# A change to a kernel

A Trainium2 kernel in raw Bass. Each change is traced through the code before it is run; then its result is given, and at the end why.

## The kernel

This version passes the check below. Parts that the changes do not touch are left out, as marked.

~~~python
from contextlib import ExitStack
from itertools import count
import concourse.bass as bass
from concourse import mybir
F32 = mybir.dt.float32
F32R = mybir.dt.float32r
U32 = mybir.dt.uint32
ALU = mybir.AluOpType
ACT = mybir.ActivationFunctionType
AX_X = mybir.AxisListType.X
P = 128
EPS = 1e-5
def pixart_block_moe(nc, t_in, out):
    x_d, cond_d, ctx_d = t_in["x"], t_in["cond_1024"], t_in["ctx_1024"]
    B, S, D = x_d.shape
    assert D == P and ctx_d.shape[1] == S == 64
    INNER = t_in["L0_xcond_attn1_wq"].shape[1]
    DH = 64
    H = INNER // DH
    HG = 8
    HH = HG // 2
    DFF = t_in["L0_xcond_ff_w2"].shape[0]
    FT = DFF // P
    E, F2, _ = t_in["L0_ffn_w1"].shape
    F = F2 // 2
    CT = 512
    NT = CT // P
    NC = B * S // CT
# ... lines 29 to 49 left out
    WS = 2 * F + 3 * P
# ... lines 51 to 54 left out
    with ctx:
        def sem(name):
            return ctx.enter_context(nc.semaphore(name))
        def sb(name, shape, dt=F32, where=ctx):
            return where.enter_context(nc.sbuf_tensor(name, shape, dt))
        ident = sb("ident", [P, P])
# ... lines 61 to 99 left out
        hr = tb_hr[:, 0:CT]
        tb3 = sb("tb3", [1, 4, TMX])
        n1 = CT * (GROUPS[0][1] - GROUPS[0][0]) // P
        tb1 = tb_hr[0:1, 0:E * n1].rearrange("p (e n) -> p e n", e=E)
# ... lines 104 to 116 stand in the diff
            b_o = sa("b_o", [P, 2, D])
            b_1 = sa("b_1", [P, 2 * FT])
            b_2 = sa("b_2", [P, 1])
            with ExitStack() as working:
# ... lines 121 to 138 stand in the diff
                st = sw("st", [P, NT, 6])
                lv = [sw(f"lv{k}", [P, 8 if k else 12, NT]) for k in range(4)]
                rt_o = sw("rt_o", [P, NT, E])
                mx = sw("mx", [P, 2, HG])
                sm = sw("sm", [P, NT, HG])
# ... lines 144 to 157 stand in the diff
                condT = sg("condT", [P, B])
                emb = sg("emb", [B, 3, 2 * D])
                ones = sg("ones", [1, P])
        with ExitStack() as phase_b:
# ... lines 162 to 168 stand in the diff
            wt = sbb("wt", [P, 2, 2 * F])
            wd = sbb("wd", [P, 2, 3 * P])
            ux = sbb("ux", [P, 2, 3 * P])
            yo = sbb("yo", [P, TB, D])
            tg = sbb("tg", [P, TB], U32)
# ... lines 174 to 180 stand in the diff
        ld_m, ld_n = sem("ld_m"), sem("ld_n")
        ld_b = sem("ld_b")
        su_pe, su_act, su_dve = sem("su_pe"), sem("su_act"), sem("su_dve")
        emb_w = sem("emb_w")
        ld_x, ld_c, ld_xa, ld_xn, ld_y1 = sem("ld_x"), sem("ld_c"), sem("ld_xa"), sem("ld_xn"), sem("ld_y1")
# ... lines 186 to 193 stand in the diff
        backf = sem("backf")
        y1_done, y2_done, u_done, x1_done = sem("y1_done"), sem("y2_done"), sem("u_done"), sem("x1_done")
# ... lines 196 to 203 left out
        ff_done, gel, glu, glu_hi, glu_lo = sem("ff_done"), sem("gel"), sem("glu"), sem("glu_hi"), sem("glu_lo")
# ... lines 205 to 228 left out
        def mm3(ps, w, m, first=True, last=True, add=False):
            for n, (i, j) in enumerate([(1, 0), (0, 1), (0, 0)]):
                mm = nc.tensor.matmul(ps, w(i), m(j), start=(first and n == 0), stop=(last and n == 2))
            return mm
        def f32(ap):
            return ap.bitcast(F32)
        FK = [(k, min(P, F - k * P)) for k in range(3)]
        assert sum(w for k, w in FK) == F
        WEf = WE[:].rearrange("p e f -> p (e f)")
        SR = [psum[i] for i in range(4)]
# ... lines 239 to 249 stand in the diff
            return SR[n % 4] if n < N1 else [psum[i] for i in (0, 1, 2, 4)][(n - N1) % 4]
        t_of = {t: n for n, t in enumerate(tiles)}
# ... lines 252 to 276 left out
        def ok(c):
            return not isinstance(c, int) or 0 <= c < NC
        def first(c):
            return isinstance(c, int) and c == 0
        def c_last(c):
            return isinstance(c, int) and c == NC - 1
        def live(i, u):
            return ok(i) if u < 2 else ok(i - 1)
        def before(i, u):
            return (i, u - 1) if u else (i - 1, 3)
        def after(i, u):
            return (i, u + 1) if u < 3 else (i + 1, 0)
        def seq(i, u):
            if first(i):
                return u
            if isinstance(i, int) and i == NC:
                return 4 * NC - 4 + u
            return 4 * i - 2 + u
# ... lines 295 to 299 left out
            for i in range(NC - 1, NC + 3):
                body(i)
# ... lines 302 to 321 stand in the diff
                  ((None, 3, "place", pl_out),))
        def place_at(c):
            return (1, 2) if isinstance(c, int) and c > NC - 3 else (4, 5)
        def misc_free(i, u):
            return [(done, i - lag + 1) for _, lag, _, done in STAGES[u] if ok(i - lag)]
# ... lines 327 to 338 left out
        def _(sp):
            sp.dma_start(rawc[:], cond_d).then_inc(ld_n, 16)
            def load_norm(n, done):
                sp.dma_start(rawn[:, n, :], t_in[f"L0_xcond_norm{n + 1}_w"]).then_inc(done, 16)
                sp.dma_start(brow[:, n, :], t_in[f"L0_xcond_norm{n + 1}_b"].unsqueeze(0)).then_inc(done, 16)
            def store_emb(lo, hi):
                last = t_of[("E", hi - 1)]
                sp.wait_ge(su_act, last + 1)
                sp.wait_ge(su_dve, last + 1)
                sp.dma_start(emb_s[:, lo * 2 * D:hi * 2 * D], emb[:, lo:hi, :].rearrange("p n k -> p (n k)")).then_inc(emb_w, 16)
            load_norm(0, ld_n)
            sp.dma_start(x_in[:], x_v[0]).then_inc(ld_x, 16)
# ... lines 351 to 357 stand in the diff
            load_attention(0)
            for n in (1, 2):
# ... lines 360 to 364 left out
            sp.dma_start(raw1[:], t_in["L0_xcond_ff_w1"]).then_inc(ld_m, 16)
            sp.dma_start(raw2[:], t_in["L0_xcond_ff_w2"].rearrange("(t p) n -> p t n", p=P)).then_inc(ld_m, 16)
            sp.dma_start(rawr[:], t_in["L0_ffn_wqkv"]).then_inc(ld_m, 16)
            for a in range(2):
                sp.dma_start(b_o[:, a, :], t_in[f"L0_xcond_attn{a + 1}_bo"].partition_broadcast(P)).then_inc(ld_b, 16)
            sp.dma_start(b_1[:], t_in["L0_xcond_ff_b1"].rearrange("(t p) -> p t", p=P), allow_slow_non_contiguous=True).then_inc(ld_b, 16)
            sp.dma_start(b_2[:], t_in["L0_xcond_ff_b2"].unsqueeze(1)).then_inc(ld_b, 16)
# ... lines 372 to 381 left out
            def load_experts(lo, hi):
                for e in range(lo, hi):
# ... lines 384 to 386 left out
                    sp.dma_start(raw_1[:, r, 0:5, :], t_in["L0_ffn_w1"][e, 0:5 * P, :].rearrange("(j p) n -> p j n", p=P)).then_inc(ld_e[r], 16)
                    sp.dma_start(raw_1[0:2 * F - 5 * P, r, 5, :], t_in["L0_ffn_w1"][e, 5 * P:2 * F, :]).then_inc(ld_e[r], 16)
                    sp.dma_start(raw_2[:, r, :], t_in["L0_ffn_w2"][e]).then_inc(ld_e[r], 16)
# ... lines 390 to 544 left out
        def _(pe):
            pe.wait_ge(consts, 3)
            pe.wait_ge(identity, 2)
            def setup(lo, hi):
                for n, tile in enumerate(tiles):
                    if lo <= n < hi:
                        setup_tile(n, tile)
            def setup_tile(n, tile):
                ps = setup_bank(n)
                if n >= 4:
                    pe.wait_ge(su_dve, n - 3)
                if tile[0] == "T":
                    _, a, k, g = tile
# ... lines 558 to 572 stand in the diff
                elif tile[0] == "C":
                    pe.wait_ge(ld_n, 48)
                    mm = nc.tensor.transpose(ps[:, 0:B], rawc[:], ident[:])
                else:
                    pe.wait_ge(su_dve, t_of[("C",)] + 1)
# ... lines 578 to 580 left out
                    mm = nc.tensor.matmul(ps[:, 0:2 * D], ones[:], brow[:, tile[1], :], start=False, stop=True)
                mm.then_inc(su_pe, 1)
            def wait(w):
                pe.wait_ge(*w)
            def keys(i, u, h, bank):
                a, g = divmod(u, 2)
                if a == 0:
                    pe.wait_ge(hx_lo[0], i + 1)
                else:
# ... lines 590 to 638 stand in the diff
                    mm = nc.tensor.transpose(bank[:, k * P:(k + 1) * P], src(k), ident[:])
                mm.then_inc(done, 1)
# ... lines 641 to 646 left out
            def glu_up(c, f):
# ... lines 648 to 651 left out
                elif c_last(c):
                    pe.wait_ge(glu, n - 1)
                elif not (isinstance(n, int) and n < 1):
                    pe.wait_ge(glu, n)
                for bank, col in zip(glu_banks(c, f), (f * P, DFF + f * P)):
                    mm = mm3(bank[:], lambda k: W1[:, k, col:col + P], lambda k: h3[:, k, :])
                mm.then_inc(ff_done, 1)
            def glu_down(c, f):
                pe.wait_ge(glu_lo, FT * c + f + 1)
                mm3(psF[:], lambda k: W2[:, k, f, :], lambda k: glu_buffers(c, f)[1][:, k, :], first=f == 0, last=f == FT - 1).then_inc(f2_done, 1)
            def router(c):
                for t in range(NT):
                    mm = nc.tensor.matmul(psM[:, t * 3 * E:(t + 1) * 3 * E], hr[:, t * P:(t + 1) * P], WR[:], start=True, stop=True)
                mm.then_inc(rm_done, 1)
            def place(c):
                bank = psM
# ... lines 668 to 675 left out
                nc.tensor.matmul(bank[:, 0:NT * E], allone[:], mc[:].rearrange("p t e -> p (t e)"), start=False, stop=True).then_inc(pl_done, 1)
# ... lines 677 to 681 left out
            def expert_turn(e):
# ... lines 683 to 687 left out
                bank = expert_bank(e, 0)
                for j in range(4):
                    mm = nc.tensor.transpose(bank[:, j * P:(j + 1) * P], raw_1[:, r, j, :], ident[:])
                mm.then_inc(eu_pe, 1)
                bank = expert_bank(e, 1)
                nc.tensor.transpose(bank[:, 0:P], raw_1[:, r, 4, :], ident[:])
                nc.tensor.transpose(bank[:, P:P + 64], raw_1[0:64, r, 5, :], ident[0:64, 0:64])
                mm = nc.tensor.transpose(bank[:, P + 64:2 * P + 64], raw_2[:, r, 0:P], ident[:])
                mm.then_inc(eu_pe, 1)
                bank = expert_bank(e, 2)
                nc.tensor.transpose(bank[:, 0:P], raw_2[:, r, P:2 * P], ident[:])
                mm = nc.tensor.transpose(bank[0:F - 2 * P, P:2 * P], raw_2[:, r, 2 * P:F], ident[:])
# ... lines 700 to 706 left out
            def up(n, r):
                b = r % 2
                used = None if isinstance(n, int) and n < 2 else n - 2
                if isinstance(n, int) and n - GLU_TILE in (0, 1):
                    pe.wait_ge(glu, FT * NC - 1 + n - GLU_TILE)
# ... lines 712 to 720 left out
            def half_up(bank, r, at):
                for k, w in FK:
                    mm = nc.tensor.matmul(bank[0:w, k * P:(k + 1) * P], wt[:, r % 2, at + k * P:at + k * P + w], xT[:, r % 2, :], start=True, stop=True)
                mm.then_inc(up_pe, 1)
            def down(n, r):
# ... lines 726 to 729 left out
                for k, w in FK:
                    mm = nc.tensor.matmul(bY[:, 0:D], ux[0:w, r % 2, k * P:(k + 1) * P], wd[0:w, r % 2, k * P:(k + 1) * P],
                                          start=k == 0, stop=k == 2)
                mm.then_inc(y_pe, 1)
# ... lines 734 to 750 left out
            def slot(i, u):
                here, last, then = live(i, u), live(*before(i, u)), live(*after(i, u))
# ... lines 753 to 772 stand in the diff
                    bank = banks[j % len(banks)]
# ... lines 774 to 783 stand in the diff
                        pe.wait_ge(f2_out, i - 2)
                    if kind == "v":
                        values(i, u, x, bank)
# ... lines 787 to 794 stand in the diff
                            wait(w)
# ... lines 796 to 806 left out
                for h in range(HG):
# ... lines 808 to 822 left out
                    if u == 2 and h == 3 and ok(i - 2) and not c_last(i - 2):
                        if here:
                            pe.wait_ge(sub_done, 4 * seq(i, u) + 4)
# ... lines 826 to 834 left out
                    if glu_here and h in (1, 3, 5):
                        if here and h == 1:
                            pe.wait_ge(sub_done, 4 * seq(i, u) + 4)
# ... lines 838 to 840 left out
                    if u == 3 and ok(i - 3) and h == place_at(i - 3)[0]:
                        for w in misc_free(li, lu):
                            wait(w)
                        place(i - 3)
                    fill(i, u, h)
                    if at_glu(i, u, h):
# ... lines 847 to 865 stand in the diff
            tiles_pe(START[2] - 1, last=True)
        @block.scalar
        def _(act):
            def copy(o, i):
                return nc.scalar.activation(o, i, ACT.Copy)
            def setup(lo, hi):
                for n, tile in enumerate(tiles):
                    if lo <= n < hi:
                        setup_copy(n, tile)
            def setup_copy(n, tile):
                ps = setup_bank(n)
                act.wait_ge(su_pe, n + 1)
                if tile[0] == "T":
                    _, a, k, g = tile
                    op = copy(wT[a][k][:, 4 * g:4 * g + 2, :].rearrange("p a b -> p (a b)"), ps[:, 0:2 * P])
# ... lines 881 to 889 stand in the diff
                    op = copy(condT[:, 0:B // 2], ps[:, 0:B // 2])
                else:
                    op = copy(emb[:, tile[1], D:2 * D], ps[:, D:2 * D])
                op.then_inc(su_act, 1)
# ... lines 894 to 906 stand in the diff
            def ln_hi(c, k):
                act.wait_ge(hx[k], c + 1)
                if k != 2:
                    copy(hr if k == 3 else hf[k][:], ln_bank(c, k)[:]).then_inc(hx_hi[k], 1)
                if k in (0, 2):
                    copy((hk if k == 0 else h3)[:, 0, :], ln_bank(c, k)[:]).then_inc(hx_hi[k], 1)
            def glu_act(c, f):
# ... lines 914 to 922 left out
                nc.scalar.activation(glu_buffers(c, f)[0], glu_banks(c, f)[1][:], ACT.Gelu, bias=b_1[:, FT + f:FT + f + 1]).then_inc(gel, 1)
            def glu_split(c, f):
                n = FT * c + f
                act.wait_ge(glu, n + 1)
                if not (isinstance(n, int) and n < 1):
                    act.wait_ge(f2_done, n - 1 if c_last(c) and f else n)
                gate, halves = glu_buffers(c, f)
                copy(halves[:, 0, :], gate).then_inc(glu_hi, 1)
# ... lines 931 to 936 left out
            def out_glu(c):
                act.wait_ge(f2_done, FT * c + FT)
                if not first(c):
                    act.wait_ge(rt_done, c)
                nc.scalar.activation(oT[:], psF[:], ACT.Identity, bias=b_2[:, 0:1]).then_inc(f2_out, 1)
            def mix_out(c):
                act.wait_ge(rm_done, c + 1)
                copy(oT[:, 0:NT * 3 * E], psM[:, 0:NT * 3 * E]).then_inc(mix_cp, 1)
# ... lines 945 to 973 left out
            def copy_a(n, r):
                if not (isinstance(n, int) and n < 2):
                    act.wait_ge(up_pe, 2 * n - 3)
                copy(wt[:, r % 2, 0:F], WEf[:, bass.ds(place_of(r), F)]).then_inc(wa_cp, 1)
# ... lines 978 to 996 left out
            def fill(i, u, h):
                for n in tiles_at(i, u, h):
                    if n == 0:
                        act.wait_ge(tb_done, 1)
                        act.wait_ge(eu_act, 3 * E)
                        act.wait_ge(o_done[1], NC)
# ... lines 1003 to 1006 left out
            def tiles_act(d, last=False):
                for r in range(TB):
                    step_act(TB * d + r, r, d if r >= 1 else d - 1, last and r == TB - 1)
            def slot(i, u):
# ... lines 1011 to 1025 stand in the diff
                             (0, 3, router_exp), (8, -1, lambda c: ln_hi(c, 0))),
                         3: ((3, 3, gate_exp),)}[u]
                for h in range(HG + 1):
# ... lines 1029 to 1038 left out
                    if h < HG and then:
                        keys_hi(*after(i, u), h, bank_of(i, u, "k", h))
# ... lines 1041 to 1052 stand in the diff
            act.wait_ge(ld_b, 64)
            rounds(act, lambda i: [slot(i, u) for u in range(4)])
# ... lines 1055 to 1062 left out
        def _(dve):
# ... lines 1064 to 1067 left out
            def setup(lo, hi):
                for n, tile in enumerate(tiles):
                    if lo <= n < hi:
                        setup_rest(n, tile)
            def setup_rest(n, tile):
                ps = setup_bank(n)
                dve.wait_ge(su_act, n + 1)
# ... lines 1075 to 1084 stand in the diff
                    op = tensor(lo, ps[:].rearrange("p (a b) -> p a b", a=4), f32(hi), ALU.subtract)
                elif tile[0] == "R":
                    op = nc.vector.tensor_copy(WR[:, 2 * E:], ps[:, 2 * E:3 * E])
                elif tile[0] == "C":
                    op = nc.vector.tensor_copy(condT[:, B // 2:], ps[:, B // 2:B])
                else:
                    op = nc.vector.tensor_scalar(emb[:, tile[1], 0:D], ps[:, 0:D], 1.0, None, ALU.add)
                op.then_inc(su_dve, 1)
            def heads(ap):
                return ap.rearrange("p (h k) -> p h k", h=HG)
# ... lines 1095 to 1113 stand in the diff
                    nc.vector.bn_stats(s[:, t, :], src[:, t, :]).then_inc(stat[k], 1)
                dve.wait_ge(stat[k], z + 4)
                me, M2e, mo, M2o = s[:, :, 1], s[:, :, 2], s[:, :, 4], s[:, :, 5]
                tensor(v[:, 0, :], me, mo, ALU.add).then_inc(stat[k], 1)
                tensor(v[:, 1, :], me, mo, ALU.subtract).then_inc(stat[k], 1)
# ... lines 1119 to 1141 left out
            def ln1_mod(c):
# ... lines 1143 to 1150 left out
                tensor(h1[:], h1[:], mod[:, :, D:2 * D], ALU.add).then_inc(mods[0], 1)
# ... lines 1152 to 1248 left out
            def place_out(c):
                bank = psM
# ... lines 1251 to 1353 left out
            def fill(i, u, h):
                for n in tiles_at(i, u, h):
                    if n == 0:
                        dve.wait_ge(tb_done, 1)
                        dve.wait_ge(eu_act, 3 * E)
                        dve.wait_ge(o_done[1], NC)
# ... lines 1360 to 1363 left out
            def no_pause():
                pass
# ... lines 1366 to 1371 stand in the diff
                    if here:
                        peak(i, u, p)
# ... lines 1374 to 1387 left out
                if isinstance(i, int) and (i, u) == (NC, 0):
                    table_a(0, no_pause)
                    table_b(0, no_pause)
                    table_c(0, no_pause)
# ... lines 1392 to 1401 stand in the diff
                    if u == 3 and ok(i - 2) and not c_last(i - 2) and h in (3, 5, 7):
                        glu_mul(i - 2, h // 2)
                    if u == 3 and ok(i - 2) and not c_last(i - 2) and h in (4, 6, 8):
# ... lines 1405 to 1407 left out
                            stage(i - lag)
                    fill(i, u, h)
# ... lines 1410 to 1421 stand in the diff
            tensor(W2[:, 1], raw2[:], f32(W2[:, 0]), ALU.subtract).then_inc(su_dve, 1)
            rounds(dve, lambda i: [slot(i, u) for u in range(4)])
# ... lines 1424 to 1455 left out
        def _(pool):
            nc.gpsimd.memset(ident[:], 0.0).then_inc(identity, 1)
# ... lines 1458 to 1471 left out
            def number(dst, pattern, start, by):
                n = [count for _, count in pattern]
                size = int(n[0] * (n[1] if len(n) > 1 else 1))
                src = iot[:, 0:size] if len(n) == 1 else iot[:, 0:size].rearrange("p (a b) -> p a b", a=n[0])
# ... lines 1476 to 1589 left out
            def slot(i, u):
                here = live(i, u)
# ... lines 1592 to 1597 left out
                for h in range(HG + 1):
                    if h < NT and here:
                        prob(i, u, h)
                    for at, lag, stage in hooks:
                        if at == h and ok(i - lag):
# ... lines 1603 to 1608 stand in the diff
            ln1_rstd(0)
# ... lines 1610 to 1629 left out
def kernel(**inputs):
# ... lines 1631 to 1635 left out
    arrays, t_in = {}, {}
    for name in _INS:
        a = _np.ascontiguousarray(inputs[name])
        arrays[f"in_{name}_dram"] = a
        t_in[name] = nc.dram_tensor(f"in_{name}_dram", a.shape, _mybir.dt.from_np(a.dtype), kind="ExternalInput").ap()
# ... lines 1641 to 1644 left out
~~~

## The check

Each version is built for the chip and then run in the instruction-level simulator with its race detector on. The run must end, and the outputs must be finite and agree with the reference within bounds. A version can fail by a data race, a semaphore race, a deadlock, NaN or inf, wrong values, a read of memory that it has not written, or a refusal by the build. The simulator fills memory that was never written with NaN and refuses most reads of bytes that still belong to an earlier tile.

## Change 1, to the kernel above

~~~diff
--- before.py
+++ after.py
@@ -104,13 +104,13 @@
         with ExitStack() as phase_a:
             def sa(name, shape, dt=F32):
                 return sb(name, shape, dt, phase_a)
-            M0, V0 = sa("M0", [P, 2, H, D], F32R), sa("V0", [P, 2, H, D], F32R)
+            M0, WV0, WO0 = sa("M0", [P, 2, H, D], F32R), sa("WV0", [P, 2, INNER], F32R), sa("WO0", [P, H // 2, D])
             hk = sa("hk", [P, 2, CT], F32R)
             hf0 = sa("hf0", [P, CT])
             x_in = sa("x_in", [P, NT, D])
             h1 = sa("h1", [P, NT, D])
-            M1, V1 = sa("M1", [P, 2, H, D], F32R), sa("V1", [P, 2, H, D], F32R)
-            Mw, Vw = [M0, M1], [V0, V1]
+            M1, WV1, WO1 = sa("M1", [P, 2, H, D], F32R), sa("WV1", [P, 2, INNER], F32R), sa("WO1", [P, H // 2, D])
+            Mw, WV, WO = [M0, M1], [WV0, WV1], [WO0, WO1]
             W1 = sa("W1", [P, 2, 2 * DFF], F32R)
             W2 = sa("W2", [P, 2, FT, D], F32R)
             WR = sa("WR", [P, 3 * E])
@@ -121,18 +121,19 @@
                 def sw(name, shape, dt=F32):
                     return sb(name, shape, dt, working)
                 kp = sw("kp", [P, HG, CT])
-                vp = sw("vp", [P, 2 * NT, CT])
+                vp = sw("vp", [P, NT, CT])
+                os = sw("os", [P, HH, CT])
                 pr = sw("pr", [P, NT, CT])
                 pt = sw("pt", [P, NT, CT])
                 hf = [hf0, sw("hf1", [P, CT])]
                 cT = sw("cT", [P, 2, CT], F32R)
                 c_in = sw("c_in", [P, NT, D])
-                mod = sw("mod", [P, NT, 2 * D])
                 h3 = sw("h3", [P, 2, CT], F32R)
                 tmp = sw("tmp", [P, NT, D])
                 res = sw("res", [P, NT, D])
                 y1r = sw("y1r", [P, NT, D])
                 y2r = sw("y2r", [P, NT, D])
+                mod = sw("mod", [P, NT, 2 * D])
                 gl = sw("gl", [P, 2, CT], F32R)
                 oT = sw("oT", [P, CT])
                 htm = sw("htm", [P, NT, D])
@@ -144,14 +145,15 @@
             with ExitStack() as staging:
                 def sg(name, shape, dt=F32):
                     return sb(name, shape, dt, staging)
-                raw, rawo = [], []
-                for a in range(2):
-                    raw.append([sg(f"raw{a}{k}", [P, INNER]) for k in range(3)])
-                    rawo.append(sg(f"rawo{a}", [P, H // 2, D]))
+                raw, wT = [[], []], [[], []]
+                raw[0] += [sg("raw00", [P, INNER]), sg("raw01", [P, INNER])]
+                wT[0] += [sg("wT00", [P, H // 2, P]), sg("wT01", [P, H // 2, P])]
+                raw[0].append(sg("raw02", [P, INNER]))
+                raw[1] += [sg(f"raw1{k}", [P, INNER]) for k in range(3)]
+                wT[1] += [sg(f"wT1{k}", [P, H // 2, P]) for k in range(2)]
                 raw1 = sg("raw1", [P, 2 * DFF])
                 raw2 = sg("raw2", [P, FT, D])
                 rawr = sg("rawr", [3 * E, D])
-                wT = [[sg(f"wT{a}{k}", [P, H // 2, P]) for k in range(3)] for a in range(2)]
                 rawn = sg("rawn", [P, 3, 2 * D])
                 brow = sg("brow", [1, 3, 2 * D])
                 rawc = sg("rawc", [B, D])
@@ -162,7 +164,7 @@
             def sbb(name, shape, dt=F32):
                 return sb(name, shape, dt, phase_b)
             WE = sbb("WE", [P, E, WS])
-            skip = sbb("skip", [P, 8 * H * D + 3 * CT + 2 * NT * D - E * WS + 4 * DFF + 2 * FT * D + 2 * D + 64 + 32])
+            skip = sbb("skip", [P, 5 * H * D + 4 * INNER + 3 * CT + 2 * NT * D - E * WS + 4 * DFF + 2 * FT * D + 2 * D + 64 + 32])
             xr = sbb("xr", [P, TB, RW])
             xT = sbb("xT", [P, 2, P])
             sl = sbb("sl", [P, 2, 3 * P])
@@ -174,7 +176,8 @@
             cb = [[sbb(f"cb{q}{k}", [P, NT * D]) for k in range(3)] for q in range(4)]
         psum = [ctx.enter_context(nc.psum_tensor(f"ps{i}", [P, CT], F32)) for i in range(8)]
         psS, psM, psT, psF, psO = psum[0:2], psum[2], psum[3:6], psum[6], psum[7]
-        RINGS = ([psS[0], *psT, psF, psS[1]], [psS[0], *psT, psF, psS[1]], [psF, *psT], [psT[2], psT[0], psT[1]])
+        TURNED, WEIGHED, SCORED = [*psT, psS[0]], [*psT, psS[1]], [psS[0], *psT]
+        RINGS = ([*psT, *psS, psF], [*psT, *psS, psF], [*psT, psF], [*psT])
         FIRST_KEYS = [psum[5], psum[6], psum[3]]
         consts, identity = sem("consts"), sem("identity")
         ld_w = [sem(f"ld_w{a}") for a in range(2)]
@@ -186,8 +189,10 @@
         ld_mod = [sem(f"ld_mod{n}") for n in range(3)]
         s_done, max_done, sub_done, exp_done = sem("s_done"), sem("max_done"), sem("sub_done"), sem("exp_done")
         sum_done, rec_done, prob_done = sem("sum_done"), sem("rec_done"), sem("prob_done")
-        T_done, pt_done = sem("T_done"), sem("pt_done")
-        v_done, vp_even, vp_odd = sem("v_done"), sem("vp_even"), sem("vp_odd")
+        T_done, pt_act, pt_dve = sem("T_done"), sem("pt_act"), sem("pt_dve")
+        wv_hi, wv_lo = sem("wv_hi"), sem("wv_lo")
+        v_done, vp_done = sem("v_done"), sem("vp_done")
+        w_done, os_done = sem("w_done"), sem("os_done")
         k_done, kp_done = sem("k_done"), sem("kp_done")
         o_done = [sem(f"o_done{a}") for a in range(2)]
         bias_done = [sem(f"bias_done{a}") for a in range(2)]
@@ -239,11 +244,10 @@
         tiles = [("C",), ("E", 0)]
         NE = len(tiles)
         def attention_tiles(a):
-            return ([("T", a, k, g) for k in range(3) for g in range(H // 8)]
-                    + [("M", a, g) for g in range(H // 4)] + [("V", a, g) for g in range(H // 4)])
+            return ([("T", a, k, g) for k in range(2) for g in range(H // 8)]
+                    + [("M", a, g) for g in range(H // 4)])
         tiles += attention_tiles(0)
         N1 = len(tiles)
-        NV = N1 - H // 4
         tiles += attention_tiles(1) + [("E", 1), ("E", 2), ("R",)]
         NSU = len(tiles)
         def setup_bank(n):
@@ -302,20 +306,21 @@
         def k_count(i, u, h):
             return HG * seq(i, u) + h + 1
         EARLY = 2
-        def v_count(i, u, s):
-            return 2 * NT * seq(i, u) + s + 1
+        def v_count(i, u, t):
+            return NT * seq(i, u) + t + 1
         def products(i, u):
-            return ([("v", s) for s in range(2 * NT)] if live(i, u) else []) + ([("k", h) for h in range(HG)] if live(*after(i, u)) else [])
+            return ([("v", t) for t in range(NT)] if live(i, u) else []) + ([("k", h) for h in range(HG)] if live(*after(i, u)) else [])
         def bank_of(i, u, kind, x):
             return RINGS[u][products(i, u).index((kind, x)) % len(RINGS[u])]
         def emptied(i, u, kind, x):
-            return [(vp_even, v_count(i, u, x)), (vp_odd, v_count(i, u, x))] if kind == "v" else [(kp_done, k_count(*after(i, u), x))]
+            return [(vp_done, v_count(i, u, x))] if kind == "v" else [(kp_done, k_count(*after(i, u), x))]
         def left_in(i, u, bank):
             made = [at for at in products(i, u) if bank_of(i, u, *at) is bank]
             return emptied(i, u, *made[-1]) if made else []
-        def half_of(s):
-            t, e = divmod(s, 2)
-            return t, slice(64 * e, 64 * e + 64)
+        def turned(i, u, p):
+            return (pt_dve if p % 2 else pt_act), 2 * seq(i, u) + p // 2 + 1
+        def weighed(i, u, j):
+            return os_done, HH * seq(i, u) + j + 1
         STAGES = (((2, 1, "ln2", hx_hi[1]), (4, 1, "context", cx_lo), (6, 3, "backf", x1_done)),
                   ((4, 3, "ln4", hx_hi[3]), (7, 3, "router", mix_cp)),
                   ((2, 2, "ln3", hx_lo[2]), (6, -1, "ln1", hx_lo[0])),
@@ -351,7 +356,7 @@
             def load_attention(a):
                 for k, n in enumerate(("wq", "wk", "wv")):
                     sp.dma_start(raw[a][k][:], t_in[f"L0_xcond_attn{a + 1}_{n}"]).then_inc(ld_w[a], 16)
-                sp.dma_start(rawo[a][:], t_in[f"L0_xcond_attn{a + 1}_wo"].rearrange("(t p) n -> p t n", p=P)).then_inc(ld_w[a], 16)
+                sp.dma_start(WO[a][:], t_in[f"L0_xcond_attn{a + 1}_wo"].rearrange("(t p) n -> p t n", p=P)).then_inc(ld_w[a], 16)
             def load_mod(c, n):
                 for s in range(2):
                     sp.dma_start(mod[64 * s:64 * s + 64], emb_v[c, n, s].partition_broadcast(64)).then_inc(ld_mod[n], 16)
@@ -558,15 +563,13 @@
                     pe.wait_ge(ld_w[a], 64)
                     for i in range(4):
                         mm = nc.tensor.transpose(ps[:, i * P:(i + 1) * P], raw[a][k][:, (4 * g + i) * P:(4 * g + i + 1) * P], ident[:])
-                elif tile[0] in "MV":
-                    kind, a, g = tile
-                    pe.wait_ge(su_dve, t_of[("T", a, 2, 1)] + 1)
+                elif tile[0] == "M":
+                    _, a, g = tile
+                    pe.wait_ge(su_dve, t_of[("T", a, 1, 1)] + 1)
                     for i in range(4):
                         h = 8 * (g // 2) + 2 * i + g % 2
                         lo = 64 * (h % 2)
-                        w = wT[a][1 if kind == "M" else 2][lo:lo + 64, h // 2, :]
-                        m = wT[a][0][lo:lo + 64, h // 2, :] if kind == "M" else rawo[a][lo:lo + 64, h // 2, :]
-                        mm = nc.tensor.matmul(ps[:, i * P:(i + 1) * P], w, m, start=True, stop=True)
+                        mm = nc.tensor.matmul(ps[:, i * P:(i + 1) * P], wT[a][1][lo:lo + 64, h // 2, :], wT[a][0][lo:lo + 64, h // 2, :], start=True, stop=True)
                 elif tile[0] == "R":
                     pe.wait_ge(ld_m, 112)
                     mm = nc.tensor.transpose(ps[:, 0:3 * E], rawr[:], ident[0:3 * E, 0:3 * E])
@@ -590,49 +593,65 @@
                     pe.wait_ge(cx_lo, i)
                 src = hk if a == 0 else cT
                 mm3(bank[:], lambda k: Mw[a][:, k, g * HG + h, :], lambda k: src[:, k, :]).then_inc(k_done, 1)
-            def values(i, u, s, bank):
+            def values(i, u, t, bank):
                 a, g = divmod(u, 2)
-                t, e = divmod(s, 2)
-                heads = slice(HG * g + HH * e, HG * g + HH * e + HH)
                 src = hk if a == 0 else cT
-                mm3(bank[:], lambda k: src[:, k, t * P:(t + 1) * P],
-                    lambda k: Vw[a][:, k, heads, :].rearrange("p h d -> p (h d)")).then_inc(v_done, 1)
+                mm3(bank[:], lambda k: src[:, k, t * P:(t + 1) * P], lambda k: WV[a][:, k, g * CT:(g + 1) * CT]).then_inc(v_done, 1)
+            def turn(i, u, p):
+                for w in left_in(i, u, TURNED[p]):
+                    wait(w)
+                pe.wait_ge(prob_done, 4 * seq(i, u) + p + 1)
+                for k in range(4):
+                    mm = nc.tensor.transpose(TURNED[p][:, k * P:(k + 1) * P], pr[:, p, k * P:(k + 1) * P], ident[:])
+                mm.then_inc(T_done, 1)
+            step = pe.alloc_register("step")
+            def weigh(i, u, pair):
+                j0, j1 = 2 * pair, 2 * pair + 1
+                if pair == 0:
+                    pe.wait_ge(vp_done, v_count(i, u, NT - 1))
+                    wait(turned(i, u, 0))
+                    wait(turned(i, u, 1))
+                else:
+                    for w in left_in(i, u, WEIGHED[3]):
+                        wait(w)
+                for t in range(NT):
+                    if pair == 0 and t > 1:
+                        wait(turned(i, u, t))
+                    if t == 0 or pair == 0 and t > 1:
+                        pe.reg_mov(step, t)
+                    for flip in range(2):
+                        for odd in range(2):
+                            for e, j in ((flip, j0), (1 - flip, j1)):
+                                keep = slice(64 * e, 64 * e + 64)
+                                h = 2 * j + odd
+                                g, c = divmod(h, HH)
+                                mm = nc.tensor.matmul(WEIGHED[j][64 * odd:64 * odd + 64, t * P + 64 * e:t * P + 64 * e + 64], vp[keep, t, 64 * h:64 * h + 64],
+                                                      pt[keep, t, c * P + 64 * g:c * P + 64 * g + 64], start=True, stop=True)
+                mm.then_inc(w_done, 1)
             def scores(i, u, p):
-                n = 4 * seq(i, u) + p
                 if p == 0:
                     pe.wait_ge(kp_done, k_count(i, u, HG - 1))
                     if u == 2:
                         pe.wait_ge(hx_hi[1], i)
-                if not (isinstance(n, int) and n < 2):
-                    pe.wait_ge(sub_done, n - 1)
+                elif live(*before(i, u)):
+                    wait(weighed(*before(i, u), p - 1))
+                bank = SCORED[p][:].rearrange("p (c s k) -> p c s k", c=HH, s=2)
                 for s in range(2):
                     cols = slice(p * P + 64 * s, p * P + 64 * s + 64)
-                    mm = nc.tensor.matmul(psS[p % 2][64 * s:64 * s + 64, :].rearrange("p (h k) -> p h k", h=HG),
-                                          hf[u // 2][:, cols], kp[:, :, cols], start=True, stop=True)
+                    for g in range(2):
+                        mm = nc.tensor.matmul(bank[64 * g:64 * g + 64, :, s, :], hf[u // 2][:, cols], kp[:, HH * g:HH * g + HH, cols], start=True, stop=True)
                 mm.then_inc(s_done, 1)
-            def turn(i, u, p):
-                n = 4 * seq(i, u) + p
-                for w in left_in(i, u, psT[p]) if p < 3 else [(pt_done, n - 2)]:
-                    wait(w)
-                pe.wait_ge(prob_done, n + 1)
-                for k in range(4):
-                    mm = nc.tensor.transpose(psT[p % 3][:, k * P:(k + 1) * P], pr[:, p, k * P:(k + 1) * P], ident[:])
-                mm.then_inc(T_done, 1)
-            def weigh(i, u, p):
-                n = 4 * seq(i, u) + p
+            def project(i, u, j):
                 a, g = divmod(u, 2)
-                if p == 0 and u == 0 and ok(i - 2):
+                if j == 0 and u == 0 and ok(i - 2):
                     pe.wait_ge(y2_done, i - 1)
-                if p == 0 and u == 2:
+                if j == 0 and u == 2:
                     pe.wait_ge(y1_done, i + 1 if ok(i) else NC)
-                pe.wait_ge(pt_done, n + 1)
-                pe.wait_ge(vp_even, v_count(i, u, 2 * p + 1))
-                pe.wait_ge(vp_odd, v_count(i, u, 2 * p + 1))
-                for m in range(4):
-                    for s in range(2):
-                        mm = nc.tensor.matmul(psO[64 * s:64 * s + 64, p * D:(p + 1) * D], pt[:, p, m * P + 64 * s:m * P + 64 * s + 64],
-                                              vp[:, 2 * p + s, m * D:(m + 1) * D], start=(g == 0 and p == 0 and m == 0), stop=(g == 1 and p == NT - 1 and m == 3))
-                if g == 1 and p == NT - 1:
+                wait(weighed(i, u, j))
+                for t in range(NT):
+                    mm = nc.tensor.matmul(psO[:, t * D:(t + 1) * D], os[:, j, t * P:(t + 1) * P], WO[a][:, HH * g + j, :],
+                                          start=(g == 0 and j == 0 and t == 0), stop=(g == 1 and j == HH - 1 and t == NT - 1))
+                if g == 1 and j == HH - 1:
                     mm.then_inc(o_done[a], 1)
             def turn4(bank, done, src):
                 for k in range(4):
@@ -753,20 +772,22 @@
                 li, lu = before(i, u)
                 if last:
                     for p in range(NT):
+                        if p == NT - 1 and u == 3 and ok(i - 2) and not c_last(i - 2):
+                            pe.wait_ge(glu, FT * (i - 2) + 1)
+                        if p == NT - 1 and u == 0 and ok(i - 3):
+                            pe.wait_ge(glu, FT * (i - 2))
                         turn(li, lu, p)
                 if u == 0 and ok(i - 3) and not c_last(i - 3):
                     glu_down(i - 3, FT - 1)
+                if last:
+                    for pair in range(2):
+                        weigh(li, lu, pair)
                 if here:
-                    if u == 3 and ok(i - 2):
-                        pe.wait_ge(glu, FT * (i - 2) + 1)
-                    if u == 0 and ok(i - 3):
-                        pe.wait_ge(glu, FT * (i - 2))
-                    scores(i, u, 0)
-                for p in range(NT):
-                    if here and p < NT - 1:
-                        scores(i, u, p + 1)
-                    if last:
-                        weigh(li, lu, p)
+                    for p in range(NT):
+                        scores(i, u, p)
+                if last:
+                    for j in range(HH):
+                        project(li, lu, j)
                 def product(kind, x):
                     made, banks = products(i, u), RINGS[u]
                     j = made.index((kind, x))
@@ -774,10 +795,8 @@
                     if j >= len(banks):
                         for w in emptied(i, u, *made[j - len(banks)]):
                             wait(w)
-                    elif bank in psT and last:
-                        pe.wait_ge(pt_done, 4 * seq(li, lu) + (4, 2, 3)[psT.index(bank)])
-                    elif bank in psS and here:
-                        pe.wait_ge(sub_done, 4 * seq(i, u) + 3 + psS.index(bank))
+                    elif bank in SCORED and here:
+                        pe.wait_ge(sub_done, 4 * seq(i, u) + SCORED.index(bank) + 1)
                     elif bank in psS and isinstance(i, int) and i == NC:
                         pe.wait_ge(eu_act, 3 * E)
                     elif bank is psF and u < 2 and ok(i - 3):
@@ -787,8 +806,8 @@
                     else:
                         keys(*after(i, u), x, bank)
                 if here:
-                    for s in range(2 * NT):
-                        product("v", s)
+                    for t in range(NT):
+                        product("v", t)
                 def misc(lag, stage, evacuated=None):
                     if ok(i - lag):
                         for w in misc_free(i, u)[:evacuated] if evacuated else misc_free(li, lu):
@@ -847,19 +866,17 @@
                         for f in range(FT - 2, FT):
                             glu_down(NC - 1, f)
                 fill(i, u, HG)
-            setup(0, NV)
+            setup(0, N1)
             pe.wait_ge(mods[0], 2)
             turn4(ln_bank(0, 0), hx[0], lambda t: h1[:, t, :])
-            setup(NV, N1)
-            pe.wait_ge(su_dve, NV)
+            pe.wait_ge(su_dve, N1)
             for h in range(HG):
-                if h == 2:
-                    pe.wait_ge(su_dve, N1)
                 if h >= len(FIRST_KEYS):
                     pe.wait_ge(kp_done, h + 1 - len(FIRST_KEYS))
                 keys(0, 0, h, FIRST_KEYS[h % len(FIRST_KEYS)])
             setup(N1, NSU)
             pe.wait_ge(su_dve, NSU)
+            pe.wait_ge(wv_lo, 2)
             rounds(pe, lambda i: [slot(i, u) for u in range(4)])
             with pe.Fori(EARLY_TILES // TB, START[2] - 1) as d:
                 tiles_pe(d)
@@ -881,9 +898,6 @@
                 elif tile[0] == "M":
                     _, a, g = tile
                     op = copy(Mw[a][:, 0, 8 * (g // 2) + g % 2:8 * (g // 2) + 8:2, :], ps[:].rearrange("p (a b) -> p a b", a=4))
-                elif tile[0] == "V":
-                    _, a, g = tile
-                    op = copy(Vw[a][:, 0, HH * g:HH * g + HH, :], ps[:].rearrange("p (a b) -> p a b", a=HH))
                 elif tile[0] == "R":
                     op = copy(WR[:, 0:2 * E], ps[:, 0:2 * E])
                 elif tile[0] == "C":
@@ -894,13 +908,15 @@
             def exp(i, u, p):
                 act.wait_ge(sub_done, 4 * seq(i, u) + p + 1)
                 nc.scalar.activation(pr[:, p, :], pr[:, p, :], ACT.Exp, scale=SCALE).then_inc(exp_done, 1)
-            def turn_hi(i, u, p):
+            def turn_out(i, u, p):
                 act.wait_ge(T_done, 4 * seq(i, u) + p + 1)
-                copy(pt[:, p, :], psT[p % 3][:]).then_inc(pt_done, 1)
-            def values_hi(i, u, s):
-                t, rows_to = half_of(s)
-                act.wait_ge(v_done, v_count(i, u, s))
-                copy(vp[rows_to, 2 * t, :], bank_of(i, u, "v", s)[0:64, :]).then_inc(vp_even, 1)
+                copy(pt[:, p, :], TURNED[p][:]).then_inc(pt_act, 1)
+            def weighed_out(i, u, j):
+                act.wait_ge(w_done, 2 * seq(i, u) + j // 2 + 1)
+                copy(os[:, j, :], WEIGHED[j][:]).then_inc(os_done, 1)
+            def values_out(i, u, t):
+                act.wait_ge(v_done, v_count(i, u, t))
+                copy(vp[:, t, :], bank_of(i, u, "v", t)[:]).then_inc(vp_done, 1)
             def keys_hi(i, u, h, bank):
                 act.wait_ge(k_done, k_count(i, u, h))
                 copy(kp[:, h, :], bank[:]).then_inc(kp_done, 1)
@@ -1011,15 +1027,18 @@
                 here, last, then = live(i, u), live(*before(i, u)), live(*after(i, u))
                 li, lu = before(i, u)
                 if last:
-                    for p in range(NT):
-                        turn_hi(li, lu, p)
+                    for p in (0, 2):
+                        turn_out(li, lu, p)
                 if u == 0 and ok(i - 3):
                     out_glu(i - 3)
+                if last:
+                    for j in range(HH):
+                        weighed_out(li, lu, j)
                 if here:
                     for p in range(NT):
                         exp(i, u, p)
-                    for s in range(2 * NT):
-                        values_hi(i, u, s)
+                    for t in range(NT):
+                        values_out(i, u, t)
                 hooks = {0: ((3, 1, lambda c: ln_hi(c, 1)), (5, 1, context)),
                          1: ((5, 3, lambda c: ln_hi(c, 3)), (6, 3, rows_copy), (8, 3, mix_out)),
                          2: ((3, 2, lambda c: ln_hi(c, 2)), (5, 2, lambda c: c_last(c) or glu_act(c, 0)), (6, 2, lambda c: c_last(c) or glu_split(c, 0)),
@@ -1041,12 +1060,16 @@
                     if isinstance(i, int) and (i, u) == (NC, 0) and h < HG:
                         expert_copy(h)
                     fill(i, u, h)
-            setup(0, NV)
+            def split_values(a):
+                act.wait_ge(ld_w[a], 64)
+                copy(WV[a][:, 0, :], raw[a][2][:]).then_inc(wv_hi, 1)
+            setup(0, N1)
             ln_hi(0, 0)
-            setup(NV, N1)
+            split_values(0)
             for h in range(HG):
                 keys_hi(0, 0, h, FIRST_KEYS[h % len(FIRST_KEYS)])
             setup(N1, NSU)
+            split_values(1)
             act.wait_ge(ld_m, 112)
             copy(W1[:, 0, :], raw1[:]).then_inc(su_act, 1)
             copy(W2[:, 0], raw2[:]).then_inc(su_act, 1)
@@ -1075,10 +1098,6 @@
                 if tile[0] == "T":
                     _, a, k, g = tile
                     op = nc.vector.tensor_copy(wT[a][k][:, 4 * g + 2:4 * g + 4, :].rearrange("p a b -> p (a b)"), ps[:, 2 * P:])
-                elif tile[0] == "V":
-                    _, a, g = tile
-                    hi, lo = (Vw[a][:, k, HH * g:HH * g + HH, :] for k in range(2))
-                    op = tensor(lo, ps[:].rearrange("p (a b) -> p a b", a=HH), f32(hi), ALU.subtract)
                 elif tile[0] == "M":
                     _, a, g = tile
                     hi, lo = (Mw[a][:, k, 8 * (g // 2) + g % 2:8 * (g // 2) + 8:2, :] for k in range(2))
@@ -1095,19 +1114,18 @@
             def peak(i, u, p):
                 n = 4 * seq(i, u) + p
                 dve.wait_ge(s_done, n + 1)
-                nc.vector.tensor_reduce(mx[:, p % 2, :], heads(psS[p % 2][:]), AX_X, ALU.max).then_inc(max_done, 1)
+                nc.vector.tensor_reduce(mx[:, p % 2, :], heads(SCORED[p][:]), AX_X, ALU.max).then_inc(max_done, 1)
                 dve.wait_ge(max_done, n + 1)
-                tensor(heads(pr[:, p, :]), heads(psS[p % 2][:]), mx[:, p % 2, :].unsqueeze(2).broadcast_to([P, HG, 64]), ALU.subtract).then_inc(sub_done, 1)
+                tensor(heads(pr[:, p, :]), heads(SCORED[p][:]), mx[:, p % 2, :].unsqueeze(2).broadcast_to([P, HG, 64]), ALU.subtract).then_inc(sub_done, 1)
             def total(i, u, p):
                 n = 4 * seq(i, u) + p
                 dve.wait_ge(exp_done, n + 1)
                 nc.vector.tensor_reduce(sm[:, p, :], heads(pr[:, p, :]), AX_X, ALU.add).then_inc(sum_done, 1)
                 dve.wait_ge(sum_done, n + 1)
                 nc.vector.reciprocal(sm[:, p, :], sm[:, p, :]).then_inc(rec_done, 1)
-            def values_odd(i, u, s):
-                t, rows_to = half_of(s)
-                dve.wait_ge(v_done, v_count(i, u, s))
-                nc.vector.tensor_copy(vp[rows_to, 2 * t + 1, :], bank_of(i, u, "v", s)[64:128, :]).then_inc(vp_odd, 1)
+            def turn_out(i, u, p):
+                dve.wait_ge(T_done, 4 * seq(i, u) + p + 1)
+                nc.vector.tensor_copy(pt[:, p, :], TURNED[p][:]).then_inc(pt_dve, 1)
             def ln_stats(k, c, src):
                 z, v, s = 12 * c, lv[k], st
                 for t in range(NT):
@@ -1366,6 +1384,9 @@
             def slot(i, u):
                 here, last, then = live(i, u), live(*before(i, u)), live(*after(i, u))
                 li, lu = before(i, u)
+                if last:
+                    for p in (1, 3):
+                        turn_out(li, lu, p)
                 for p in range(NT):
                     if u == 2 and p == 2 and ok(i - 3):
                         router_peak(i - 3)
@@ -1392,10 +1413,7 @@
                     table_d(0, no_pause)
                 if here:
                     total(i, u, 2)
-                    values_odd(i, u, 0)
                     total(i, u, 3)
-                    for s in range(1, 2 * NT):
-                        values_odd(i, u, s)
                 for h in range(HG + 1):
                     if at_glu(i, u, h):
                         glu_rows(NC - 1)
@@ -1410,12 +1428,16 @@
             setup(0, NE)
             ln1_stats(0)
             ln1_norm(0)
-            setup(NE, NV - H // 4)
+            def split_values(a):
+                dve.wait_ge(wv_hi, a + 1)
+                tensor(WV[a][:, 1, :], raw[a][2][:], f32(WV[a][:, 0, :]), ALU.subtract).then_inc(wv_lo, 1)
+            setup(NE, N1 - H // 4)
             ln1_mod(0)
-            setup(NV - H // 4, NV)
+            setup(N1 - H // 4, N1)
             ln_lo(0, 0)
-            setup(NV, N1)
+            split_values(0)
             setup(N1, NSU)
+            split_values(1)
             dve.wait_ge(su_act, NSU + 1)
             tensor(W1[:, 1, :], raw1[:], f32(W1[:, 0, :]), ALU.subtract).then_inc(su_dve, 1)
             dve.wait_ge(su_act, NSU + 2)
@@ -1603,6 +1625,7 @@
                             stage(i - lag)
                     for n in tiles_at(i, u, h):
                         if n == 0:
+                            pool.wait_ge(o_done[1], NC)
                             tag(0, 0, 0)
                             tag(1, 1, 0)
                         step_pool(n, n % TB, n // TB, (n + 2) // TB)
~~~

### Trace

**Step 1, the hunks.**
- Phase A: V0/V1 become WV0/WV1 `[P, 2, INNER]` and WO0/WO1 `[P, H // 2, D]`.
- Working: vp drops to NT rows, os `[P, HH, CT]` is added, mod moves behind y2r.
- Staging: rawo and the third wT of each attention go; the rest is reordered.
- Phase B: the size of skip changes.
- PSUM: TURNED = banks 3,4,5,0; WEIGHED = 3,4,5,1; SCORED = 0,3,4,5. RINGS become 3,4,5,0,1,6 (slots 0,1), 3,4,5,6 (slot 2), 3,4,5 (slot 3).
- Semaphores: pt_act, pt_dve, wv_hi, wv_lo, vp_done, w_done, os_done replace pt_done, vp_even, vp_odd.
- Setup: the V tiles and NV go; M waits on T(a,1,1).
- Helpers: v_count, emptied, turned, weighed.
- SP: wo is loaded straight into WO.
- PE: new values, turn, weigh, scores, project; the slot order and product waits change.
- ACT, DVE: turn copies are split by parity, os copies and split_values are added.
- Pool: a wait on o_done[1] at tile 0.

**Step 2, space.** Group slices of CT=512 with two groups imply INNER=1024, H=16. Phase A before: 8·H·D = 16384 floats. Now M0+M1 = 8192, WV = 4·1024 = 4096, WO = 2·1024 = 2048, together 14336 = 5·H·D + 4·INNER, exactly the new skip term. vp 2048 + os 2048 equals the old vp 4096, so the working size is unchanged. Space shrinks.

**Step 3, the WE overlay.** WE sits over the front of phase A. F=352 (2F−5P=64) gives WS=1088. E is not printed; with 8 experts WE is 8704 floats, and M0 4096 + WV0 2048 + WO0 1024 + hk 1024 + hf0 512 = 8704. Does a live buffer lie there? `expert_copy(h)` runs at (NC,0). The last attention-0 use is project of (NC-1,1), in slot (NC-1,2), earlier on PE than the expert transposes. Matmuls complete in program order, so eu_pe covers those reads.

**Step 4, staging under working.** raw00, raw01, wT00, wT01 fill 0..4096, which is kp. First keys are written after k_done, and PE had passed `pe.wait_ge(su_dve, N1)`. raw02 and raw1k fill 4096..8192 (vp, os). Could values(0,0) overwrite raw02, or the os copies raw12, before the splits read them? `pe.wait_ge(wv_lo, 2)` precedes rounds, and wv_lo follows wv_hi, so both readers are finished. wT10/wT11 lie under pr, written only after s_done, past the a=1 M tiles. mod at 17408 now lies past staging, which ends near 14500 when DFF=512. c_in (13824..14336) now falls near emb. The SP lines that issue and gate the first c_in load are left out, so nothing can be decided there.

**Step 5, setup.** tiles: C, E0, four T, four M, so N1=10. M waits for su_dve ≥ 6, the four T tiles. DVE runs 0..2, ln1, 2..6, ln1_mod, 6..10, ln_lo, split. PE reaches tile 9 needing su_dve 6, available before ln1_mod. `mods[0] ≥ 2` comes from ln1_mod, which of the emb tiles needs only tile 0. No cycle. WO has ld_w[a] ≥ 64 waited in the T tiles.

**Step 6, scores layout.** Stationary is 64 queries, output partitions 64g, columns (c,s,k), moving is heads HH·g..+4. The output is 64 rows × 256 columns per matmul, so four fill one bank. All have start=True and none accumulates. heads() takes groups of 64 columns = (c,s), so max and sum go over k. Transposed block c has rows (s,k), columns (g,q).

**Step 7, weigh layout.** h=2j+odd, g,c=divmod(h,4): h=5 (j=2, odd=1) gives g=1, c=1 and reads pt columns 192..255, head 5. vp rows 64e are sequence e, columns 64h. Output rows 64·odd, columns t·128+64e. os row r of slice j is inner index 128j+r; WO slice 4g+j matches. project starts once (g=0,j=0,t=0); t=1..3 find bits clear and overwrite, later j accumulate. Finite and right.

**Step 8, row tiles.** weigh mixes K rows 0..63 and 64..127 in one bank. The Trainium skill's page on PSUM says different row tiles must not access one bank together. Order for j0,j1 = 0,1: (e0,j0)(e1,j1)(e0,j0)(e1,j1)(e1,j0)(e0,j1)... At each flip the bank of j0 changes row tile just after a matmul of that same row tile in the other bank: (e1,j1) then (e1,j0). At the turn of t: (e0,j1) then (e0,j0). Those neighbours use different column tiles for odd, so whether the row group alone serialises them is not stated. MATMULs do complete in program order, which TensorE's page states, and written regions are disjoint. No byte is raced; a bank conflict check remains the exposure. It stays open rather than closed.

**Step 9, banks in a middle slot.** turn p waits left_in of 3,4,5,0. weigh pair 0 writes 3,4 after turned 0,1; t=2,3 wait turned 2,3; pair 1 writes 5 (turned 2) and 1 (left_in). scores 0 writes 0 after turned 3; scores p writes WEIGHED[p-1] after `weighed(*before(i, u), p - 1)`. Products into SCORED banks wait sub_done index+1; bank 1 is free because project 3 waited os_done. Slot 3 has no ring use of 0 or 1, and the GLU occupants are covered by the glu waits placed before turn 3.

**Step 10, first and last slots.** (0,0): no last; kp_done 8 covers bank 3. (1,0): no last; the keys of slot (0,3) used 3,4,5, and kp_done covers them. seq gives 0,1 then 2 for (1,0). (NC,1): k0 now lands in bank 3 without the eu_act wait which bank 0 used to impose first. Do the expert banks include 3? expert_bank is left out; the guard names only psS, so no printed line shows a conflict. (NC,3): v in 3,4,5,3; turn 3 on bank 0 relies on prob_done, after the scores were read, and on the glu wait placed before it.

**Step 11, counts and cycles.** pt_act and pt_dve add 2 per slot, w_done 2, os_done 4, vp_done 4: matching `turned`, `weighed`, v_count and `2 * seq + j // 2 + 1`. ACT order: turns 0,2, out_glu, os, exp, values. PE order: turn, glu_down, weigh, scores, project, values. out_glu needs glu_down, issued before weigh. DVE copies 1,3 before peak. No cycle.

**Step 12, reuse.** pt, os and vp are rewritten after T_done, w_done and v_done, each behind the earlier PE reads. pr is rewritten after s_done, past turned. Pool's tags over old working bytes gain the o_done[1] wait.

**Step 13, weighing.** Every printed dependency closes. The riskiest access is weigh's mixed row tiles in one bank, carried by in-order completion and the flip order; next come the unseen c_in gate and expert_bank. A pass is the forecast, with a race as the alternative.

Verdict before the run: it passes the check (chance of passing: 66 in 100).

### Result

The version failed with a data race.

~~~text
PsumBankConflict: PSUM bank conflict (core 0): PE WRITE(ps3) and the earlier PE WRITE(ps3) both use PSUM bank 3, partitions 0-31, and nothing orders them: the earlier instruction is PE instruction #169 and engine PE is only synchronized with PE instructions through #160. PSUM collision: two Tensor Engine matmuls from different row tiles (stationary operands at SBUF partitions 0 and 64, tiling mode 64x64) write the same PSUM bank quadrant (partitions 0-63 and 0-63) without ordering. The PE array runs different row tiles of one tiling mode concurrently; on trn2 this is NRT error 1004 (PSUM_COLLISION) at 4 or more fp32 columns per matmul and silently wrong sums at 1-2 columns.
Prior Instruction I-1823 :  PE Matmult wait:S[pt_dve]>=1 out=[dt.float32@ps3_set:[[512, 64], [1, 64]]] in=[dt.float32@pt_set:[[2048, 64], [1, 64]], dt.float32@vp_set:[[2048, 64], [1, 64]]] start_tensor_calc=True stop_tensor_calc=True tile_size=(64, 64) tile_position=(0, 0) 
Current Instruction I-1827 :  PE Matmult out=[dt.float32@ps3_set+64:[[512, 64], [1, 64]]] in=[dt.float32@pt_set+131072:[[2048, 64], [1, 64]], dt.float32@vp_set+131072:[[2048, 64], [1, 64]]] start_tensor_calc=True stop_tensor_calc=True tile_size=(64, 64) tile_position=(64, 0) 
~~~

## Trying a fix

Step 8 left this fault open. I-1823 (position (0, 0)) and I-1827 (position (64, 0)) are `weigh`'s e=0 and e=1 writes for j0, t=0 into ps3, four matmuls apart with no wait between. Banks must therefore be chosen by e; copies and `project` must follow.

~~~diff
--- before.py
+++ after.py
@@ -620,11 +620,12 @@
                     if t == 0 or pair == 0 and t > 1:
                         pe.reg_mov(step, t)
-                    for flip in range(2):
-                        for odd in range(2):
-                            for e, j in ((flip, j0), (1 - flip, j1)):
+                    for odd in range(2):
+                        for j in (j0, j1):
+                            h = 2 * j + odd
+                            g, c = divmod(h, HH)
+                            at = 64 * (j % 2 * NT + t)
+                            for e in range(2):
                                 keep = slice(64 * e, 64 * e + 64)
-                                h = 2 * j + odd
-                                g, c = divmod(h, HH)
-                                mm = nc.tensor.matmul(WEIGHED[j][64 * odd:64 * odd + 64, t * P + 64 * e:t * P + 64 * e + 64], vp[keep, t, 64 * h:64 * h + 64],
+                                mm = nc.tensor.matmul(WEIGHED[2 * pair + e][64 * odd:64 * odd + 64, at:at + 64], vp[keep, t, 64 * h:64 * h + 64],
                                                       pt[keep, t, c * P + 64 * g:c * P + 64 * g + 64], start=True, stop=True)
                 mm.then_inc(w_done, 1)
@@ -648,5 +649,5 @@
                 if j == 0 and u == 2:
                     pe.wait_ge(y1_done, i + 1 if ok(i) else NC)
-                wait(weighed(i, u, j))
+                wait(weighed(i, u, j | 1))
                 for t in range(NT):
                     mm = nc.tensor.matmul(psO[:, t * D:(t + 1) * D], os[:, j, t * P:(t + 1) * P], WO[a][:, HH * g + j, :],
@@ -914,5 +915,7 @@
             def weighed_out(i, u, j):
                 act.wait_ge(w_done, 2 * seq(i, u) + j // 2 + 1)
-                copy(os[:, j, :], WEIGHED[j][:]).then_inc(os_done, 1)
+                pair, e = divmod(j, 2)
+                rows = os[:].rearrange("p j n -> p (j n)").rearrange("p (a e k) -> p a e k", a=HH * NT, e=2)
+                copy(rows[:, 2 * NT * pair:2 * NT * pair + 2 * NT, e, :], WEIGHED[j][:].rearrange("p (a k) -> p a k", a=2 * NT)).then_inc(os_done, 1)
             def values_out(i, u, t):
                 act.wait_ge(v_done, v_count(i, u, t))
~~~

Each WEIGHED bank now receives a single row tile per slot, while its two column tiles write disjoint partitions. Eight blocks of 64 columns still fill the bank, and the copy restores the (j, t, e, k) order. Counts of w_done and os_done stay; `j | 1` covers both copies behind each slice. The remaining risks are the strided copy's view and a second fault in banks or overlays that this early stop hid, such as the unprinted c_in gate. Chance of passing: 77 in 100.

The patched version passed the check.

The run confirms that the race is gone and the outputs agree; the patched version was not run on a chip. The patch cures the fault. Each slice of `os` is now filled by two copies, so with `j | 1` the waits of `project` 0 and 2 count one more copy. The try's "must" is too strong: a wait for the first row tile's completion before the second writes would also have ordered the pair. The forecast's "receives a single row tile per slot" holds only for `weigh`'s writes: `turn` and `scores` also write banks 3, 4 and 5 in a middle slot, from all 128 partitions and behind waits.

## Why change 1 failed

The rule that decides is in the message and on the Trainium skill's PSUM page: TensorE writes from different row tiles of one tiling mode into one bank × quadrant need ordering by software, even at disjoint columns. Both give error 1004, so the hazard is real on trn2; whether this exact spacing collides was not run. Before the change, `weigh` used all 128 partitions of `pt[:, p, ...]` and `vp[:, 2 * p + s, ...]`, so it had no separate row tiles.

The trace in hindsight. Step 8 cited the right rule and wrote out the right order, then held that "MATMULs do complete in program order" and "written regions are disjoint", and left the conflict open. Completion order does not keep two row tiles from running together; the TensorE page describes them as concurrent. The rule goes by bank × quadrant, not by byte. So "No byte is raced" did not settle the step, and the exposure was a fault of the chip, not only "a bank conflict check".

Step 8 had itself said that `weigh` mixes both row tiles in one bank. It then compared only neighbouring matmuls, while the pair in the message stands four matmuls apart, and no wait lies between its two writes. The setup "M" tiles show the contrast: `h = 8 * (g // 2) + 2 * i + g % 2` keeps `lo` fixed within each tile, which fills one bank.

Step 13 said "Every printed dependency closes" although step 8 had ended open. It also rested a pass on "in-order completion and the flip order", which the cited rule does not accept. The pass of the patched version shows no second fault behind this one.

To carry over. When a change splits a matmul's contraction over ranges of SBUF partitions, list for each PSUM bank and quadrant every row tile of one tiling mode that writes it with no wait for the earlier write's completion. Two different row tiles there are a conflict, even at disjoint columns and with other matmuls in between.
